# A change to a kernel

A Trainium2 kernel in raw Bass. Each change is traced through the code before it is run; then its result is given, and at the end why.

## The inputs

From the reference program:

~~~python
kernel_name = 'mk_metaformer_d1_conv_nhwc128_9d13c5'
~~~

The reference program's inputs, by name, type and shape:

~~~text
x: float32 [4, 256, 128, 128]
L0_conv_wq: float32 [256, 256]
L0_conv_wk: float32 [256, 256]
L0_conv_wv: float32 [256, 256]
L0_conv_wo: float32 [256, 256]
L0_conv_rq: float32 [16, 16, 128, 128]
L0_conv_rk: float32 [16, 16, 128, 128]
L0_conv_rv: float32 [16, 16, 128, 128]
L0_conv_Gq: float32 [16, 1, 1, 1]
L0_conv_Gk: float32 [16, 1, 1, 1]
L0_conv_Gv1: float32 [16, 1, 1, 1]
L0_conv_Gv2: float32 [16, 1, 1, 1]
L0_ffn_gate_w: float32 [64, 128]
L0_ffn_gate_b: float32 [64]
L0_ffn_weight1: float32 [64, 129, 512]
L0_ffn_weight2: float32 [64, 513, 128]
~~~

## The kernel

This version passes the check below. Parts that the changes do not touch are left out, as marked.

~~~python
from contextlib import ExitStack
import concourse.bass as bass
from concourse import mybir
P = 128
ALU = mybir.AluOpType
ACT = mybir.ActivationFunctionType
BF16 = mybir.dt.bfloat16
F32 = mybir.dt.float32
U32 = mybir.dt.uint32
AX_X = mybir.AxisListType.X
N, C, H, W = 4, 256, 128, 128
NH = 16
HD = C // NH
PIX = H * W
CHALF = C // P
EXPERTS, TOPK, HID = 64, 8, 512
CONV_EPS, TOKEN_EPS = 1e-6, 1e-5
ROOT = float(C) ** -0.25
BANK = 512
LARGEST = 3.4e38
class Scope:
    def __init__(self, nc, ctx, phase):
        self.nc, self.ctx, self.phase = nc, ctx, phase
    def sb(self, name, shape, dt=F32):
        return self.ctx.enter_context(self.nc.sbuf_tensor(f"{self.phase}_{name}", shape, dt))
    def ps(self, name, shape, dt=F32):
        return self.ctx.enter_context(self.nc.psum_tensor(f"{self.phase}_{name}", shape, dt))
    def sem(self, name):
        return self.ctx.enter_context(self.nc.semaphore(f"{self.phase}_{name}"))
# ... lines 30 to 34 left out
def prepare(nc, d):
    with ExitStack() as ctx:
# ... lines 37 to 47 left out
        ident_zero, ident_ready = s.sem("ident_zero"), s.sem("ident_ready")
        w_loaded, gains_loaded = s.sem("w_loaded"), s.sem("gains_loaded")
        w_scaled, w_turned, w_copied, stored_w = s.sem("w_scaled"), s.sem("w_turned"), s.sem("w_copied"), s.sem("stored_w")
        rv_loaded = [s.sem(f"rv_loaded{u}") for u in range(2)]
        rv_turned, rv_copied = s.sem("rv_turned"), s.sem("rv_copied")
        rv_stored = [s.sem(f"rv_stored{u}") for u in range(2)]
        block = ctx.enter_context(nc.Block())
        @block.sync
        def _(sp):
            for m, name in enumerate(("wq", "wk", "wv", "wo")):
                sp.dma_start(w_in[:, m], d[name].rearrange("(a o) c -> o a c", a=CHALF)).then_inc(w_loaded, 16)
            for a in range(CHALF):
                for g in range(P // HD):
                    sp.dma_start(gain_v[g * HD:(g + 1) * HD, a:a + 1],
                                 d["Gv1"][a * (NH // CHALF) + g].rearrange("a b c -> a (b c)").to_broadcast([HD, 1])).then_inc(gains_loaded, 16)
            sp.dma_start(gain_rv[:, :], d["Gv2"].rearrange("h b c e -> (b c e) h").to_broadcast([P, HD])).then_inc(gains_loaded, 16)
            for t, name in enumerate(("Gq", "Gk")):
                sp.dma_start(gain_r[:, t:t + 1], d[name].rearrange("h b c e -> h (b c e)")).then_inc(gains_loaded, 16)
            with sp.Fori(0, NH // 2) as i:
                for u in range(2):
                    sp.wait_ge(rv_turned, 4 * (2 * i + u) + 4)
                    for j in (0, W // 2):
                        sp.dma_start(rv_in[u][j:j + W // 2, :, :], d["rv"][:, bass.ds(2 * i + u, 1), j:j + W // 2].rearrange("c h j w -> (h j) c w")).then_inc(rv_loaded[u], 16)
# ... lines 71 to 78 left out
        def _(act):
            with act.Fori(0, NH // 2) as i:
                for u in range(2):
                    act.wait_ge(rv_copied, 4 * (2 * i + u) + 8)
                    act.dma_start(d["rv_t"][bass.ds(2 * i + u, 1)].rearrange("h w x -> (h w) x"),
                                  rv_out[u][:, :, :].rearrange("w j c -> w (j c)")).then_inc(rv_stored[u], 16)
            for u in range(2):
                act.wait_ge(rv_stored[u], 16 * (NH // 2 + 1))
        @block.vector
        def _(dve):
# ... lines 89 to 91 left out
            dve.wait_ge(gains_loaded, 16 * (CHALF * (P // HD) + 3))
# ... lines 93 to 102 left out
            with dve.Fori(0, NH // 2) as i:
# ... lines 104 to 116 left out
        def _(pe):
# ... lines 118 to 127 left out
            with pe.Fori(0, NH // 2) as i:
                for u in range(2):
                    pe.wait_ge(rv_loaded[u], 32 * i + 32)
# ... lines 131 to 135 left out
ROWS = 8
# ... lines 137 to 139 left out
class LayerNorm:
    TICKS = 8
    def __init__(self, s, eps):
# ... lines 143 to 146 left out
        self.tick, self.squared, self.rooted = s.sem("ln_tick"), s.sem("ln_squared"), s.sem("ln_rooted")
# ... lines 148 to 152 left out
    def centre(self, dve, x, k):
        tick, base = self.tick, self.TICKS * k
        dve.wait_ge(tick, base + 2)
        return dve.tensor_tensor(self.xc[:, :, :], x, self.mean[:, :].unsqueeze(2).broadcast_to([P, GROUPS, W]), ALU.add)
# ... lines 157 to 168 left out
    def scale(self, dve, out, k):
# ... lines 170 to 179 left out
        return dve.tensor_tensor(out, self.xc[:, :, :], self.inv[:, :].unsqueeze(2).broadcast_to([P, GROUPS, W]), ALU.mult)
# ... lines 181 to 188 left out
def project(nc, d):
    with ExitStack() as ctx:
# ... lines 191 to 194 left out
        w_qk = s.sb("w_qk", [P, CHALF, NH, 2, HD])
        w_v = s.sb("w_v", [P, CHALF, C])
        qk_out = [s.sb(f"qk_out{u}", [P, 4, CHUNK]) for u in range(2)]
        v_out = [s.sb(f"v_out{u}", [P, NH, ROWS, HD]) for u in range(2)]
        qk_ps = s.ps("qk_ps", [P, 4, BANK])
        v_ps = s.ps("v_ps", [P, 4, BANK])
        ln = LayerNorm(s, CONV_EPS)
        w_loaded = s.sem("w_loaded")
        x_loaded = [s.sem(f"x_loaded{u}") for u in range(2)]
        centred, xn_ready = s.sem("centred"), s.sem("xn_ready")
        qk_done, qk_read = s.sem("qk_done"), s.sem("qk_read")
        v_done, v_read = s.sem("v_done"), s.sem("v_read")
        stored = [s.sem(f"stored{u}") for u in range(2)]
        v_stored = [s.sem(f"v_stored{u}") for u in range(2)]
# ... lines 209 to 211 left out
        def _(sp):
            for m in range(2):
                for a in range(CHALF):
                    sp.dma_start(w_qk[:, a, :, m, :], d["w_t"][m, a * P:(a + 1) * P, :].rearrange("c (h e) -> c h e", h=NH)).then_inc(w_loaded, 16)
            sp.dma_start(w_v[:, :, :], d["w_t"][2].rearrange("(a c) o -> c a o", a=CHALF)).then_inc(w_loaded, 16)
            sp.sem_inc(centred, 2)
            with sp.Fori(0, N) as n:
                with sp.Fori(0, H // ROWS // 2) as i:
                    for u in range(2):
                        k = n * (H // ROWS) + i * 2 + u
                        sp.wait_ge(centred, k + 1)
                        for a in range(CHALF):
                            sp.dma_start(x[u][:, a * ROWS:(a + 1) * ROWS, :].rearrange("c i w -> c (i w)"),
                                         x_in[bass.ds(n, 1), :, a, bass.ds((i * 2 + u) * CHUNK, CHUNK)].rearrange("n c x -> (n c) x")).then_inc(x_loaded[u], 16)
        @block.vector
        def _(dve):
            dve.sem_inc(v_done, 8)
            def body(k, u, first, last):
                def normalise(m, v):
# ... lines 231 to 234 left out
                    dve.wait_ge(v_done, 4 * m + 4)
                    ln.scale(dve, xn[v][:, :, :].rearrange("c a (i w) -> c (a i) w", w=W), m).then_inc(xn_ready, 1)
                if first:
# ... lines 238 to 242 left out
        def _(act):
            act.sem_inc(v_read, 4)
            act.sem_inc(qk_read, 4)
            for u in range(2):
                act.sem_inc(stored[u], 16)
                act.sem_inc(v_stored[u], 16)
            def body(k, u, first, last):
                def value(b):
                    act.wait_ge(v_done, 4 * k + b + 9)
                    if b == 0:
                        act.wait_ge(v_stored[u], 8 * k - 8 * u + 16)
                    act.activation(v_out[u][:, :, 2 * b:2 * b + 2, :].rearrange("w h i c -> w i h c"),
                                   v_ps[:, b].rearrange("w (i h c) -> w i h c", i=2, h=NH), ACT.Copy).then_inc(v_read, 1)
                def store(m, v):
                    act.wait_ge(qk_read, TILES * m + TILES + 4)
                    act.dma_start(d["qk"][:, bass.ds(m * CHUNK, CHUNK)].rearrange("(t o) x -> o t x", t=4), qk_out[v][:, :, :]).then_inc(stored[v], 16)
                    act.wait_ge(v_read, 4 * m + 8)
                    act.dma_start(d["v_t"][:, :, bass.ds(m * ROWS, ROWS), :].rearrange("h w i c -> w h (i c)"),
                                  v_out[v][:, :, :, :].rearrange("w h i c -> w h (i c)")).then_inc(v_stored[v], 16)
                if first:
# ... lines 263 to 265 left out
                for j in range(TILES):
                    act.wait_ge(qk_done, TILES * k + j + 1)
                    at = (j // 4) * BANK
                    act.activation(qk_out[u][:, j % 4, at:at + BANK], qk_ps[:, j % 4], ACT.Copy).then_inc(qk_read, 1)
                    if j == 1 and not first:
                        store(k - 1, 1 - u)
# ... lines 272 to 279 left out
                value(3)
                if last:
                    store(k, u)
            pipelined(act, NCHUNK, body)
            for u in range(2):
                act.wait_ge(stored[u], 16 * (NCHUNK // 2 + 1))
                act.wait_ge(v_stored[u], 16 * (NCHUNK // 2 + 1))
        @block.tensor
        def _(pe):
            pe.wait_ge(w_loaded, 80)
            with pe.Fori(0, NCHUNK // 2) as i:
                for u in range(2):
                    k = 2 * i + u
                    pe.wait_ge(xn_ready, k + 1)
                    for sub in range(2):
                        for j in range(4):
                            pe.wait_ge(qk_read, TILES * k + 4 * sub + j + 1)
                            for a in range(CHALF):
                                last = pe.matmul(qk_ps[:, j], w_qk[:, a, 4 * j:4 * j + 4].rearrange("c h t e -> c (h t e)"), xn[u][:, a, sub * BANK:(sub + 1) * BANK],
                                                 start=a == 0, stop=a == CHALF - 1)
                            last.then_inc(qk_done, 1)
                        for b in (2 * sub, 2 * sub + 1):
                            pe.wait_ge(v_read, 4 * k + b + 1)
                            for r in range(2):
                                row = 2 * b + r
                                for a in range(CHALF):
                                    last = pe.matmul(v_ps[:, b, r * C:(r + 1) * C], xn[u][:, a, row * W:(row + 1) * W], w_v[:, a, :],
                                                     start=a == 0, stop=a == CHALF - 1)
                            last.then_inc(v_done, 1)
IU = 64
HU = H // IU
UPH = N * HU
UNITS = NH * UPH
BUFS = 4
G = 4
# ... lines 315 to 325 stand in the diff
        s = Scope(nc, ctx, "att")
        rs = s.sb("rs", [P, JG, W])
        gain = s.sb("gain", [P, 1])
# ... lines 329 to 362 stand in the diff
            att_v_out = d["att_v"].rearrange("n c (i w) -> n c i w", w=W)
            def load_relative(h, a):
                for g in range(G):
                    for t in range(2):
                        at = slice(32 * g + HD * t, 32 * g + HD * t + HD)
                        j = g * JG + a * (JG // 2)
                        sp.dma_start(rs[at, a * (JG // 2):(a + 1) * (JG // 2), :].rearrange("c j w -> c (j w)"),
                                     tables[t][:, bass.ds(h, 1), j:j + JG // 2, :].rearrange("c h j w -> (c h) (j w)")).then_inc(rs_loaded[a], 16)
            def load_gain(h):
                for g in range(G):
                    for t in range(2):
                        at = slice(32 * g + HD * t, 32 * g + HD * t + HD)
                        sp.dma_start(gain[at, :], d["gain_t"][t, bass.ds(h, 1)].to_broadcast([HD, 1])).then_inc(gain_loaded, 16)
            def load_qk(h, k):
                pixel = (k // HU) * PIX + (k % HU) * IU * W
                for g in range(G):
                    sp.dma_start(qk[k % 2][32 * g:32 * g + 32, :, :],
                                 d["qk"][bass.ds(h * 32, 32), pixel:pixel + IU * W].rearrange("r (i w) -> r i w", w=W)[:, :, g * JG:(g + 1) * JG]).then_inc(qk_loaded[k % 2], 16)
            def load_own(h, k, half):
                pixel = (k // HU) * PIX + (k % HU) * IU * W + half * HROWS * W
                for t in range(2):
                    for g in range(G):
# ... lines 385 to 406 stand in the diff
                return (h, k + ahead) if k + ahead < UPH else (h + 1, k + ahead - UPH)
            def unit(h, k, u, started, left):
# ... lines 409 to 437 stand in the diff
            for k in range(2):
                load_qk(0, k)
            for half in range(2):
                load_own(0, 0, half)
            for k in range(UPH):
# ... lines 443 to 548 stand in the diff
            def read_relative(u, v, t):
                act.wait_ge(rel_done, ROUNDS * u + t + 1)
                if t == 0:
                    later(act, r_done, FILLS * (u - BUFS + 1))
# ... lines 553 to 559 stand in the diff
                for r in range(PR):
# ... lines 561 to 626 stand in the diff
                    dve.wait_ge(rel_read, ROUNDS * u + ROUNDS)
# ... lines 628 to 667 stand in the diff
            def scale_relative(h, a):
                half = slice(a * (JG // 2), (a + 1) * (JG // 2))
                pool.wait_ge(rs_loaded[a], 128 * h + 128)
# ... lines 671 to 685 stand in the diff
            with pool.Fori(0, NH - 1) as h:
                head(h, False)
            head(NH - 1, True)
def combine(nc, d):
    with ExitStack() as ctx:
        s = Scope(nc, ctx, "comb")
        PER = H // ROWS
        sum_v = [s.sb(f"sum_v{u}", [P, CHALF, CHUNK]) for u in range(2)]
        sum_r = [s.sb(f"sum_r{u}", [P, CHALF, STORES_R, ROWS, JT]) for u in range(2)]
        x = [s.sb(f"x{u}", [P, CHALF, CHUNK]) for u in range(2)]
        att = [s.sb(f"att{u}", [P, CHALF, CHUNK]) for u in range(2)]
        x1 = [s.sb(f"x1{u}", [P, CHALF, CHUNK]) for u in range(2)]
        tn = [s.sb(f"tn{u}", [P, GROUPS, W]) for u in range(2)]
        tnt = s.sb("tnt", [P, 4, BANK])
        logits = s.sb("logits", [P, P, H])
        wo = s.sb("wo", [P, CHALF, C])
        gate = s.sb("gate", [EXPERTS, W])
        gate_t = s.sb("gate_t", [P, EXPERTS])
        gate_b = s.sb("gate_b", [P, 1])
        ident = s.sb("ident", [P, P])
        top = s.sb("top", [P, TOPK])
        top_at = s.sb("top_at", [P, TOPK], U32)
        neg = s.sb("neg", [P, 1])
        expsum = s.sb("expsum", [P, 1])
        y_ps = s.ps("y_ps", [P, 4, BANK])
        t_ps = s.ps("t_ps", [P, 2, BANK])
        l_ps = s.ps("l_ps", [P, 2, BANK])
        ln = LayerNorm(s, TOKEN_EPS)
        consts_loaded, ident_zero, ident_ready, gate_turned, gate_ready = (s.sem(n) for n in ("consts_loaded", "ident_zero", "ident_ready", "gate_turned", "gate_ready"))
        loaded = [s.sem(f"loaded{u}") for u in range(2)]
        att_ready, y_done, x1_ready, centred, tn_ready = (s.sem(n) for n in ("att_ready", "y_done", "x1_ready", "centred", "tn_ready"))
        turned, tnt_ready, l_done, l_ready = (s.sem(n) for n in ("turned", "tnt_ready", "l_done", "l_ready"))
        x1_stored = [s.sem(f"x1_stored{u}") for u in range(2)]
        cleared, topped, found, negated, summed, cand_stored = (s.sem(n) for n in ("cleared", "topped", "found", "negated", "summed", "cand_stored"))
        block = ctx.enter_context(nc.Block())
        x_in, x1_out = (d[n].rearrange("n (a c) i w -> n c a (i w)", a=CHALF) for n in ("x", "out"))
        DMAS = 2 + 2 + 2
        def images(eng, body, after=None):
# ... lines 724 to 734 left out
        def _(sp):
# ... lines 736 to 739 left out
            with sp.Fori(0, N) as n:
                with sp.Fori(0, PER // 2) as i:
                    for u in range(2):
                        at = 2 * i + u
                        k = n * PER + at
                        sp.wait_ge(att_ready, 2 * k + 2)
                        for a in range(CHALF):
                            sp.dma_start(sum_v[u][:, a, :], d["att_v"].rearrange("n (a c) x -> n a c x", a=CHALF)[bass.ds(n, 1), a, :, bass.ds(at * CHUNK, CHUNK)]
                                         .rearrange("n c x -> (n c) x")).then_inc(loaded[u], 16)
                            sp.dma_start(sum_r[u][:, a].rearrange("c g i j -> c g (i j)"),
                                         d["att_r"].rearrange("n (a c) g i j -> n a c g (i j)", a=CHALF)[bass.ds(n, 1), a, :, :, bass.ds(at * ROWS * JT, ROWS * JT)]
                                         .rearrange("n c g x -> (n c) g x")).then_inc(loaded[u], 16)
                        sp.wait_ge(x1_ready, 4 * k + 4)
                        for a in range(CHALF):
                            sp.dma_start(x[u][:, a, :], x_in[bass.ds(n, 1), :, a, bass.ds(at * CHUNK, CHUNK)]
# ... lines 755 to 769 left out
        def _(pe):
# ... lines 771 to 784 left out
            def body(k, u, place):
# ... lines 786 to 791 left out
                for q in range(4):
                    pe.wait_ge(tnt_ready, 4 * k + q + 1)
                    a, rows = q // 2, range(4 * (q % 2), 4 * (q % 2) + 4)
                    for r, i in enumerate(rows):
# ... lines 796 to 798 left out
                for sub in range(2):
                    pe.wait_ge(l_ready, 2 * k + sub + 1)
                    for a in range(CHALF):
                        last = pe.matmul(l_ps[a * EXPERTS:(a + 1) * EXPERTS, sub], gate_t[:, :], tnt[:, 2 * a + sub, :], start=True, stop=True,
                                         tile_position=(0, a * EXPERTS))
# ... lines 804 to 806 left out
        def _(dve):
# ... lines 808 to 810 left out
            def residual(k, u, half_k):
                for b in range(4):
# ... lines 813 to 817 left out
                    at = slice(sub * BANK, (sub + 1) * BANK)
                    dve.tensor_tensor(x1[u][:, o, at], y_ps[:, b], x[u][:, o, at], ALU.add).then_inc(x1_ready, 1)
            def body(k, u, place):
# ... lines 821 to 823 left out
                rows = x1[u][:, :, :].rearrange("c a (i w) -> c (a i) w", w=W)
                ln.mean_of(dve, rows, k)
                ln.centre(dve, rows, k).then_inc(centred, 1)
# ... lines 827 to 831 left out
            def best(n):
                dve.wait_ge(l_ready, 2 * PER * n + 2 * PER + 2)
                dve.wait_ge(cand_stored, 48 * n + 48)
                dve.memset(neg[:, :], 0.0).then_inc(cleared, 1)
                every = logits[:, :, :].rearrange("p c i -> p (c i)")
                dve.max(top[:, :], every).then_inc(topped, 1)
                dve.wait_ge(cleared, n + 1)
# ... lines 839 to 843 left out
        def _(act):
# ... lines 845 to 851 left out
            def keep(k):
                for sub in range(2):
                    act.wait_ge(l_done, 2 * k + sub + 3)
                    row = (k % PER) * ROWS + 4 * sub
                    act.activation(logits[:, :, bass.ds(row, 4)].rearrange("p c i -> p i c"), l_ps[:, sub].rearrange("p (i c) -> p i c", i=4),
                                   ACT.Identity, bias=gate_b[:, :]).then_inc(l_ready, 1)
            def body(k, u, place):
# ... lines 859 to 862 left out
                for a in range(CHALF):
                    act.dma_start(x1_out[bass.ds(k // PER, 1), :, a, bass.ds((k % PER) * CHUNK, CHUNK)].rearrange("n c x -> (n c) x"),
                                  x1[u][:, a, :]).then_inc(x1_stored[u], 16)
                for q in range(4):
# ... lines 867 to 869 left out
                    act.activation(tnt[:, q], t_ps[:, q % 2], ACT.Copy).then_inc(tnt_ready, 1)
                if place == PER - 1:
                    keep(k)
            def exponentials(n):
# ... lines 874 to 876 left out
                act.activation(every, every, ACT.Exp, bias=neg[:, :], accum_out=expsum[:, :]).then_inc(summed, 1)
                act.wait_ge(summed, n + 1)
                for name, tile in (("cand", top), ("cand_at", top_at), ("cand_sum", expsum)):
                    act.dma_start(d[name][bass.ds(n, 1)].rearrange("n p k -> (n p) k"), tile[:, :]).then_inc(cand_stored, 16)
# ... lines 881 to 885 left out
SLOTS = N * TOPK // 2
COLS = TOPK // 2
TOKENS = N * C * H
SKIP = 2 * TOKENS
def experts(nc, d):
    with ExitStack() as ctx:
# ... lines 892 to 913 left out
        rows = s.sb("rows", [P, SLOTS, W])
# ... lines 915 to 941 left out
        m = {n: s.sem(n) for n in names}
        w_loaded = [s.sem(f"w_loaded{u}") for u in range(2)]
# ... lines 944 to 946 left out
        def _(sp):
            for a in range(2):
                at = slice(a * TOPK, (a + 1) * TOPK)
                half = slice(a * EXPERTS, (a + 1) * EXPERTS)
                sp.dma_start(cand[:, :, at], d["cand"][:, half, :].rearrange("n e k -> e n k")).then_inc(m["loaded"], 16)
                sp.dma_start(cand_at[:, :, at], d["cand_at"][:, half, :].rearrange("n e k -> e n k")).then_inc(m["loaded"], 16)
                sp.dma_start(cand_sum[:, :, a:a + 1], d["cand_sum"][:, half, :].rearrange("n e k -> e n k"), allow_slow_non_contiguous=True).then_inc(m["loaded"], 16)
# ... lines 954 to 956 left out
            with sp.Fori(0, EXPERTS // GE // 2) as i:
                for u in range(2):
                    sp.wait_ge(m["out_done"], 2 * i + u + 1)
                    sp.dma_start(w1[u][:, :, :], d["weight1"][bass.ds((2 * i + u) * GE, GE), 0:W, :].rearrange("e x h -> x e h")).then_inc(w_loaded[u], 16)
                    sp.dma_start(w2[u][:, :, :], d["weight2"][bass.ds((2 * i + u) * GE, GE), 0:HID, :].rearrange("e (p c) o -> p e (c o)", c=HC)).then_inc(w_loaded[u], 16)
        @block.gpsimd
        def _(pool):
# ... lines 964 to 976 left out
            for c in range(SLOTS):
                pool.indirect_dma_start(out=rows[:, c, :], out_offset=None, in_=table,
                                        in_offset=bass.IndirectOffsetOnAxis(ap=index_u[:, c:c + 1], axis=0)).then_inc(m["gathered"], 16)
# ... lines 980 to 986 left out
        def _(dve):
# ... lines 988 to 999 left out
            dve.tensor_tensor(off[:, :, 2:], best[:, :, :], best[:, :, 0:1].broadcast_to([EXPERTS, N, TOPK]), ALU.subtract).then_inc(m["offs"], 1)
            done(dve.tensor_copy(cand_tok[:, :, :], cand_at[:, :, :]))
            for n in range(N):
                for a in range(2):
                    at = slice(a * TOPK, (a + 1) * TOPK)
# ... lines 1005 to 1014 left out
            dve.tensor_copy(spread[:, :, :], index[:, :].unsqueeze(2).broadcast_to([P, SLOTS, P])).then_inc(m["spread_ready"], 1)
# ... lines 1016 to 1028 left out
            ln.centre(dve, rows[:, :, :], 0).then_inc(m["centred"], 1)
# ... lines 1030 to 1178 left out
~~~

## The check

Each version is built for the chip and then run in the instruction-level simulator with its race detector on. The run must end, and the outputs must be finite and agree with the reference within bounds. A version can fail by a data race, a semaphore race, a deadlock, NaN or inf, wrong values, a read of memory that it has not written, or a refusal by the build. The simulator fills memory that was never written with NaN and refuses most reads of bytes that still belong to an earlier tile. The race detector takes semaphore waits and drains, with what follows from them, as order. Queue order serves between TensorE's matmuls and transposes, except in the row-tile case below; on another engine it does not order a compute instruction's write after an earlier compute instruction's read, whatever the distance. It also counts as data races, when nothing orders them, two engines on one PSUM bank and 32-partition quadrant, reads included; two matmuls from different row tiles of one tiling mode into one bank and quadrant; and two Pool instructions in which different Q7 cores both read or both write the same 16 partitions, the cores being counted from each operand's start partition. A wait on an engine's compute instruction covers its earlier compute instructions. Most reads of SBUF or PSUM bytes last written under another tensor's name are refused, padding included.

## Change 1, to the kernel above

~~~diff
--- before.py
+++ after.py
@@ -315,11 +315,14 @@
 JG = W // G
 JB = BANK // IU
 ROUNDS = JG // JB
-PR = 8
+PR = 4
 PIECES = IU // PR
+SR = 8
+SPIECES = IU // SR
 FILLS = IU // 16
 HROWS = IU // 2
-JT = JG
+JT = JG // 2
+STORES_G = JG // JT
 STORES_R = W // JT
 def attend(nc, d):
     with ExitStack() as ctx:
@@ -329,34 +332,39 @@
         qk = [s.sb(f"qk{b}", [P, IU, JG]) for b in range(2)]
         own = [s.sb(f"own{b}", [P, 2, HROWS // G, W]) for b in range(2)]
         rv = s.sb("rv", [P, W, HD])
-        vt = s.sb("vt", [P, IU, HD])
+        vt = [s.sb(f"vt{a}", [P, HROWS, HD]) for a in range(2)]
         scores = [s.sb(f"scores{v}", [P, IU, W]) for v in range(BUFS)]
-        att_v = s.sb("att_v", [P, FILLS, 4, W])
-        att_r = s.sb("att_r", [P, IU, JT])
+        att_v = [s.sb(f"att_v{a}", [P, FILLS // 2, 4, W]) for a in range(2)]
+        att_r = [s.sb(f"att_r{a}", [P, IU, JT]) for a in range(2)]
         negmax, total, inverse = ([s.sb(f"{n}{v}", [P, IU]) for v in range(BUFS)] for n in ("negmax", "total", "inverse"))
         ps = s.ps("ps", [P, 8, BANK])
         rs_loaded = [s.sem(f"rs_loaded{a}") for a in range(2)]
         rs_ready = [s.sem(f"rs_ready{a}") for a in range(2)]
         qk_loaded = [s.sem(f"qk_loaded{b}") for b in range(2)]
         own_loaded = [s.sem(f"own_loaded{b}") for b in range(2)]
-        gain_loaded, rv_loaded, v_loaded = (s.sem(n) for n in ("gain_loaded", "rv_loaded", "v_loaded"))
-        rel_done, own_done, rel_read, added = (s.sem(n) for n in ("rel_done", "own_done", "rel_read", "added"))
-        begun, exped, summed, inverted, normed = (s.sem(n) for n in ("begun", "exped", "summed", "inverted", "normed"))
-        v_done, r_done, v_read_act, v_read_dve, r_read = (s.sem(n) for n in ("v_done", "r_done", "v_read_act", "v_read_dve", "r_read"))
-        v_stored, r_stored = s.sem("v_stored"), s.sem("r_stored")
+        v_loaded = [s.sem(f"v_loaded{a}") for a in range(2)]
+        rv_loaded = [s.sem(f"rv_loaded{b}") for b in range(FILLS)]
+        gain_loaded = s.sem("gain_loaded")
+        rel_done, own_done, rel_read, begun, added = (s.sem(n) for n in ("rel_done", "own_done", "rel_read", "begun", "added"))
+        exped, summed, inverted, normed = (s.sem(n) for n in ("exped", "summed", "inverted", "normed"))
+        v_done, r_done, v_read, r_read = (s.sem(n) for n in ("v_done", "r_done", "v_read", "r_read"))
+        cleared = s.sem("cleared")
+        v_stored = [s.sem(f"v_stored{a}") for a in range(2)]
+        r_stored = [s.sem(f"r_stored{a}") for a in range(2)]
         block = ctx.enter_context(nc.Block())
         def later(eng, semaphore, value):
             if not (isinstance(value, int) and value <= 0):
                 eng.wait_ge(semaphore, value)
         def units(eng, unit):
             for u in range(BUFS):
-                unit(u, u, u == 0, False, False)
+                unit(u, u, True, True, u >= 1, u >= 2)
             with eng.Fori(1, UNITS // BUFS - 1) as i:
                 for v in range(BUFS):
-                    unit(BUFS * i + v, v, False, False, False)
+                    unit(BUFS * i + v, v, True, True, True, True)
             for v in range(BUFS):
-                unit(UNITS - BUFS + v, v, False, v == BUFS - 1, False)
-            unit(UNITS, 0, False, True, True)
+                unit(UNITS - BUFS + v, v, True, v < BUFS - 1, True, True)
+            unit(UNITS, 0, False, False, True, True)
+            unit(UNITS + 1, 1, False, False, False, True)
         @block.sync
         def _(sp):
             tables = (d["rq"], d["rk"])
@@ -385,22 +393,22 @@
                         rows = d["qk"][bass.ds(h * 32 + t * HD, HD), pixel:pixel + HROWS * W].rearrange("r (a x) -> r a x", a=HROWS // 16)
                         sp.dma_start(own[half][32 * g:32 * g + HD, t, :, :].rearrange("r (a i) w -> r a (i w)", i=4),
                                      rows[:, :, 4 * g * W:(4 * g + 4) * W]).then_inc(own_loaded[half], 16)
-            def load_v(h, k):
-                row = (k // HU) * H + (k % HU) * IU
-                sp.dma_start(vt[:, :, :].rearrange("w i c -> w (i c)"),
-                             d["v_t"][bass.ds(h, 1), :, row:row + IU, :].rearrange("h w i c -> (h w) (i c)")).then_inc(v_loaded, 16)
-            def load_rv(h):
-                sp.dma_start(rv[:, :, :].rearrange("w j c -> w (j c)"), d["rv_t"][bass.ds(h, 1)].rearrange("h w x -> (h w) x")).then_inc(rv_loaded, 16)
-            def store(h, k, u):
+            def load_v(h, k, a):
+                row = (k // HU) * H + (k % HU) * IU + a * HROWS
+                sp.dma_start(vt[a][:, :, :].rearrange("w i c -> w (i c)"),
+                             d["v_t"][bass.ds(h, 1), :, row:row + HROWS, :].rearrange("h w i c -> (h w) (i c)")).then_inc(v_loaded[a], 16)
+            def load_rv(h, b):
+                sp.dma_start(rv[:, :, :].rearrange("w (g j) c -> w g (j c)", g=G)[:, :, b * JB * HD:(b + 1) * JB * HD],
+                             d["rv_t"][bass.ds(h, 1)].rearrange("h w (g x) -> (h w) g x", g=G)[:, :, b * JB * HD:(b + 1) * JB * HD]).then_inc(rv_loaded[b], 16)
+            def store(h, k, u, a):
                 n, row = k // HU, (k % HU) * IU
-                sp.wait_ge(v_read_act, 2 * u + 2)
-                sp.wait_ge(v_read_dve, 2 * u + 2)
+                sp.wait_ge(v_read, FILLS * u + 2 * a + 2)
                 for g in range(G):
-                    sp.dma_start(att_v_out[n, bass.ds(h * HD, HD), row:row + IU, :].rearrange("c (x g) w -> c x g w", g=G)[:, :, g, :],
-                                 att_v[32 * g:32 * g + HD, :, :, :].rearrange("c b r w -> c (b r) w")).then_inc(v_stored, 16)
-                sp.wait_ge(r_read, FILLS * u + FILLS)
+                    sp.dma_start(att_v_out[n, bass.ds(h * HD, HD), row + a * HROWS:row + (a + 1) * HROWS, :].rearrange("c (x g) w -> c x g w", g=G)[:, :, g, :],
+                                 att_v[a][32 * g:32 * g + HD, :, :, :].rearrange("c b r w -> c (b r) w")).then_inc(v_stored[a], 16)
+                sp.wait_ge(r_read, FILLS * u + 2 * a + 2)
                 for g in range(G):
-                    sp.dma_start(d["att_r"][n, bass.ds(h * HD, HD), g, row:row + IU, :], att_r[32 * g:32 * g + HD, :, :]).then_inc(r_stored, 16)
+                    sp.dma_start(d["att_r"][n, bass.ds(h * HD, HD), g * STORES_G + a, row:row + IU, :], att_r[a][32 * g:32 * g + HD, :, :]).then_inc(r_stored[a], 16)
             def before(h, k, ago):
                 return (h, k - ago) if k >= ago else (h - 1, k - ago + UPH)
             def after(h, k, ahead):
@@ -409,29 +417,38 @@
                 if started >= 1:
                     sp.wait_ge(own_done, PIECES * u)
                     load_own(h, k, 1)
-                if started >= 2:
-                    store(*before(h, k, 2), u - 2)
-                if started >= 1:
-                    ph, pk = before(h, k, 1)
-                    later(sp, v_done, FILLS * (u - 1))
-                    load_v(ph, pk)
-                    if pk == 0:
-                        later(sp, r_done, FILLS * (u - 1))
-                        load_rv(ph)
                 if left >= 2:
                     sp.wait_ge(rel_done, ROUNDS * u + ROUNDS)
                     load_qk(*after(h, k, 2))
-                fresh = left >= 2 and k == UPH - 2
-                if fresh:
+                if started >= 3:
+                    store(*before(h, k, 3), u - 3, 1)
+                if started >= 2:
+                    later(sp, v_done, FILLS * (u - 2))
+                    ph, pk = before(h, k, 2)
+                    load_v(ph, pk, 1)
+                    if pk == 0:
+                        later(sp, r_done, FILLS * (u - 2))
+                        load_rv(ph, 2)
+                        load_rv(ph, 3)
+                if k == UPH - 1 and left >= 1:
+                    load_relative(h + 1, 1)
+                if k == UPH - 2 and left >= 2:
                     load_gain(h + 1)
                     sp.wait_ge(rel_done, ROUNDS * u + ROUNDS + ROUNDS // 2)
                     load_relative(h + 1, 0)
                 if left >= 1:
                     sp.wait_ge(own_done, PIECES * u + PIECES // 2)
                     load_own(*after(h, k, 1), 0)
-                if fresh:
-                    sp.wait_ge(rel_done, ROUNDS * u + 2 * ROUNDS)
-                    load_relative(h + 1, 1)
+                if started >= 2:
+                    store(*before(h, k, 2), u - 2, 0)
+                if started >= 1:
+                    ph, pk = before(h, k, 1)
+                    later(sp, v_done, FILLS * (u - 2) + FILLS // 2)
+                    load_v(ph, pk, 0)
+                    if pk == 0:
+                        later(sp, r_done, FILLS * (u - 2) + FILLS // 2)
+                        load_rv(ph, 0)
+                        load_rv(ph, 1)
             load_gain(0)
             for a in range(2):
                 load_relative(0, a)
@@ -443,106 +460,105 @@
                 unit(0, k, k, k, 2)
             with sp.Fori(1, NH - 1) as h:
                 for k in range(UPH):
-                    unit(h, k, UPH * h + k, 2, 2)
+                    unit(h, k, UPH * h + k, 3, 2)
             for k in range(UPH):
-                unit(NH - 1, k, UPH * (NH - 1) + k, 2, UPH - 1 - k)
-            store(NH - 1, UPH - 2, UNITS - 2)
+                unit(NH - 1, k, UPH * (NH - 1) + k, 3, UPH - 1 - k)
+            store(NH - 1, UPH - 3, UNITS - 3, 1)
+            sp.wait_ge(v_done, FILLS * (UNITS - 2))
+            load_v(NH - 1, UPH - 2, 1)
+            store(NH - 1, UPH - 2, UNITS - 2, 0)
+            sp.wait_ge(v_done, FILLS * (UNITS - 2) + FILLS // 2)
+            load_v(NH - 1, UPH - 1, 0)
+            store(NH - 1, UPH - 2, UNITS - 2, 1)
             sp.wait_ge(v_done, FILLS * (UNITS - 1))
-            load_v(NH - 1, UPH - 1)
-            store(NH - 1, UPH - 1, UNITS - 1)
-            sp.wait_ge(v_stored, 64 * UNITS)
-            sp.wait_ge(r_stored, 64 * UNITS)
+            load_v(NH - 1, UPH - 1, 1)
+            for a in range(2):
+                store(NH - 1, UPH - 1, UNITS - 1, a)
+            for a in range(2):
+                sp.wait_ge(v_stored[a], 64 * UNITS)
+                sp.wait_ge(r_stored[a], 64 * UNITS)
         @block.tensor
         def _(pe):
-            def relative(u, b, t):
-                if t == 0:
-                    pe.wait_ge(qk_loaded[b], 64 * (u // 2) + 64)
-                    later(pe, r_read, FILLS * (u - 2))
-                    later(pe, v_read_act, 2 * (u - 2))
-                    later(pe, v_read_dve, 2 * (u - 2))
-                else:
-                    pe.wait_ge(rel_read, ROUNDS * u + t)
-                if t % (ROUNDS // 2) == 0:
-                    pe.wait_ge(rs_ready[t // (ROUNDS // 2)], u // UPH + 1)
-                for jj in range(JB):
-                    for g in range(G):
-                        last = pe.matmul(ps[:, 4 + g, jj * IU:(jj + 1) * IU], rs[32 * g:32 * g + 32, t * JB + jj, :],
-                                         qk[b][32 * g:32 * g + 32, :, t * JB + jj], start=True, stop=True, tile_position=(32 * g, 0))
-                last.then_inc(rel_done, 1)
+            def relative(u, b, t, quarters):
+                if 0 in quarters:
+                    if t == 0:
+                        pe.wait_ge(qk_loaded[b], 64 * (u // 2) + 64)
+                    if t % (ROUNDS // 2) == 0:
+                        pe.wait_ge(rs_ready[t // (ROUNDS // 2)], u // UPH + 1)
+                    later(pe, rel_read, ROUNDS * u + t)
+                for x in quarters:
+                    for jj in range(x * JB // 4, (x + 1) * JB // 4):
+                        for g in range(G):
+                            last = pe.matmul(ps[:, 2 + g, jj * IU:(jj + 1) * IU], rs[32 * g:32 * g + 32, t * JB + jj, :],
+                                             qk[b][32 * g:32 * g + 32, :, t * JB + jj], start=True, stop=True, tile_position=(32 * g, 0))
+                if 3 in quarters:
+                    last.then_inc(rel_done, 1)
             def own_scores(u, p):
-                half, block16 = p // (PIECES // 2), (p % (PIECES // 2)) // 2
+                half, g = p // (PIECES // 2), p % G
                 if p % (PIECES // 2) == 0:
                     pe.wait_ge(own_loaded[half], 128 * u + 128)
                 later(pe, added, PIECES * u + p - 1)
-                for r in range(4):
-                    for gg in range(2):
-                        g = 2 * (p % 2) + gg
-                        at = block16 * 4 + r
-                        last = pe.matmul(ps[:, g, r * W:(r + 1) * W], own[half][32 * g:32 * g + HD, 1, at, :], own[half][32 * g:32 * g + HD, 0, at, :],
-                                         start=True, stop=True, tile_position=(32 * g, 0))
+                for r in range(PR):
+                    at = (p // G) % (HROWS // 16) * PR + r
+                    last = pe.matmul(ps[:, p % 2, r * W:(r + 1) * W], own[half][32 * g:32 * g + HD, 1, at, :], own[half][32 * g:32 * g + HD, 0, at, :],
+                                     start=True, stop=True, tile_position=(32 * g, 0))
                 last.then_inc(own_done, 1)
-            def sums_with_v(u, v, b, bank):
-                if b == 0:
-                    pe.wait_ge(v_loaded, 16 * u + 16)
-                pe.wait_ge(normed, PIECES * u + 2 * b + 2)
-                for r in range(4):
+            def sums_with_v(u, v, b, quarters):
+                if 0 in quarters:
+                    if b % (FILLS // 2) == 0:
+                        pe.wait_ge(v_loaded[b // (FILLS // 2)], 16 * u + 16)
+                    pe.wait_ge(normed, SPIECES * u + 2 * b + 2)
+                    later(pe, v_read, FILLS * u + b)
+                for r in quarters:
                     for g in range(G):
                         i = 16 * b + 4 * r + g
-                        last = pe.matmul(ps[32 * g:32 * g + HD, bank, r * W:(r + 1) * W], vt[:, i, :], scores[v][:, i, :],
+                        last = pe.matmul(ps[32 * g:32 * g + HD, 6, r * W:(r + 1) * W], vt[i // HROWS][:, i % HROWS, :], scores[v][:, i, :],
                                          start=True, stop=True, tile_position=(0, 32 * g))
-                last.then_inc(v_done, 1)
-            def sums_with_r(u, v, b, bank):
-                if b == 0:
-                    pe.wait_ge(rv_loaded, (u // UPH) * 16 + 16)
-                    pe.wait_ge(normed, PIECES * u + PIECES)
-                for jj in range(JB):
-                    for g in range(G):
-                        last = pe.matmul(ps[32 * g:32 * g + HD, bank, jj * IU:(jj + 1) * IU], rv[:, g * JG + b * JB + jj, :], scores[v][:, :, g * JG + b * JB + jj],
-                                         start=True, stop=True, tile_position=(0, 32 * g))
-                last.then_inc(r_done, 1)
-            def unit(u, v, first, last, gone):
-                ahead, o = not last, (v + 1) % 2
-                if not gone:
-                    own_scores(u, 0)
-                    if isinstance(u, int) and u < 2:
-                        pe.wait_ge(rel_read, ROUNDS * (u + 1))
+                if 3 in quarters:
+                    last.then_inc(v_done, 1)
+            def sums_with_r(u, v, b, quarters):
+                if 0 in quarters:
+                    pe.wait_ge(rv_loaded[b], (u // UPH) * 16 + 16)
+                    if b == 0:
+                        pe.wait_ge(normed, SPIECES * u + SPIECES)
+                    later(pe, r_read, FILLS * u + b)
+                for x in quarters:
+                    for jj in range(x * JB // 4, (x + 1) * JB // 4):
+                        for g in range(G):
+                            j = g * JG + b * JB + jj
+                            last = pe.matmul(ps[32 * g:32 * g + HD, 7, jj * IU:(jj + 1) * IU], rv[:, j, :], scores[v][:, :, j],
+                                             start=True, stop=True, tile_position=(0, 32 * g))
+                if 3 in quarters:
+                    last.then_inc(r_done, 1)
+            def unit(u, v, now, ahead, late, sums):
+                b, o = (v - 2) % BUFS, (v + 1) % 2
+                for t in range(FILLS):
+                    if now:
+                        own_scores(u, 4 * t)
                     if ahead:
-                        relative(u + 1, o, 0)
-                    own_scores(u, 1)
+                        relative(u + 1, o, t, (0, 1))
+                    if sums:
+                        sums_with_v(u - 2, b, t, (0, 1))
+                    if now:
+                        own_scores(u, 4 * t + 1)
                     if ahead:
-                        relative(u + 1, o, 1)
-                    own_scores(u, 2)
-                    own_scores(u, 3)
+                        relative(u + 1, o, t, (2,))
+                    if sums:
+                        sums_with_r(u - 2, b, t, (0,))
+                        sums_with_v(u - 2, b, t, (2, 3))
+                    if now:
+                        own_scores(u, 4 * t + 2)
                     if ahead:
-                        relative(u + 1, o, 2)
-                    own_scores(u, 4)
-                    own_scores(u, 5)
-                    if ahead:
-                        relative(u + 1, o, 3)
-                    own_scores(u, 6)
-                    own_scores(u, 7)
-                if not first:
-                    b = (v - 1) % BUFS
-                    if ahead:
-                        pe.wait_ge(rel_read, ROUNDS * (u + 2))
-                    else:
-                        pe.wait_ge(v_read_act, 2 * (u - 1))
-                        pe.wait_ge(v_read_dve, 2 * (u - 1))
-                        pe.wait_ge(r_read, FILLS * (u - 1))
-                    sums_with_v(u - 1, b, 0, 4)
-                    sums_with_r(u - 1, b, 0, 5)
-                    sums_with_r(u - 1, b, 1, 6)
-                    sums_with_v(u - 1, b, 1, 7)
-                    pe.wait_ge(v_read_act, 2 * (u - 1) + 1)
-                    sums_with_v(u - 1, b, 2, 4)
-                    pe.wait_ge(r_read, FILLS * (u - 1) + 1)
-                    sums_with_r(u - 1, b, 2, 5)
-                    pe.wait_ge(r_read, FILLS * (u - 1) + 2)
-                    sums_with_r(u - 1, b, 3, 6)
-                    pe.wait_ge(v_read_dve, 2 * (u - 1) + 1)
-                    sums_with_v(u - 1, b, 3, 7)
+                        relative(u + 1, o, t, (3,))
+                    if sums:
+                        sums_with_r(u - 2, b, t, (1, 2))
+                    if now:
+                        own_scores(u, 4 * t + 3)
+                    if sums:
+                        sums_with_r(u - 2, b, t, (3,))
+            pe.wait_ge(cleared, 1)
             for t in range(ROUNDS):
-                relative(0, 0, t)
+                relative(0, 0, t, (0, 1, 2, 3))
             units(pe, unit)
         @block.scalar
         def _(act):
@@ -553,7 +569,7 @@
                     later(act, v_done, FILLS * (u - BUFS + 1))
                 for gg in range(2):
                     last = act.activation(scores[v][:, :, :].rearrange("w i (g j) -> w i g j", g=G)[:, :, 2 * gg:2 * gg + 2, t * JB:(t + 1) * JB],
-                                          ps[:, 4 + 2 * gg:4 + 2 * gg + 2, :].rearrange("w g (j i) -> w i g j", i=IU), ACT.Copy)
+                                          ps[:, 2 + 2 * gg:4 + 2 * gg, :].rearrange("w g (j i) -> w i g j", i=IU), ACT.Copy)
                 last.then_inc(rel_read, 1)
             def exp_piece(u, v, p):
                 act.wait_ge(added, PIECES * u + p + 1)
@@ -561,66 +577,40 @@
                     i = p * PR + r
                     last = act.activation(scores[v][:, i, :], scores[v][:, i, :], ACT.Exp, bias=negmax[v][:, i:i + 1], scale=-1.0)
                 last.then_inc(exped, 1)
-            def read_v(u, b, bank):
-                act.wait_ge(v_done, FILLS * u + b + 1)
-                if b == 0:
-                    later(act, v_stored, 64 * u)
-                act.activation(att_v[:, b].rearrange("p r w -> p (r w)"), ps[:, bank, :], ACT.Copy).then_inc(v_read_act, 1)
-            def read_r(u, b, bank):
+            def read_r(u, b):
                 act.wait_ge(r_done, FILLS * u + b + 1)
-                if b == 0:
-                    later(act, r_stored, 64 * u)
-                act.activation(att_r[:, :, b * JB:(b + 1) * JB], ps[:, bank, :].rearrange("p (j i) -> p i j", i=IU), ACT.Copy).then_inc(r_read, 1)
-            def unit(u, v, first, last, gone):
-                b, o = (v - 1) % BUFS, (v + 1) % BUFS
-                if not first:
-                    exp_piece(u - 1, b, 6)
-                if not last:
-                    read_relative(u + 1, o, 0)
-                if not first:
-                    exp_piece(u - 1, b, 7)
-                if not last:
-                    read_relative(u + 1, o, 1)
-                if not gone:
-                    exp_piece(u, v, 0)
-                if not last:
-                    read_relative(u + 1, o, 2)
-                if not gone:
-                    exp_piece(u, v, 1)
-                if not last:
-                    read_relative(u + 1, o, 3)
-                if not gone:
-                    exp_piece(u, v, 2)
-                    exp_piece(u, v, 3)
-                if not first:
-                    read_v(u - 1, 0, 4)
-                    read_r(u - 1, 0, 5)
-                if not gone:
-                    exp_piece(u, v, 4)
-                if not first:
-                    read_r(u - 1, 1, 6)
-                    read_v(u - 1, 2, 4)
-                if not gone:
-                    exp_piece(u, v, 5)
-                if not first:
-                    read_r(u - 1, 2, 5)
-                    read_r(u - 1, 3, 6)
+                if b % 2 == 0:
+                    later(act, r_stored[b // 2], 64 * u)
+                act.activation(att_r[b // 2][:, :, (b % 2) * JB:(b % 2 + 1) * JB], ps[:, 7, :].rearrange("p (j i) -> p i j", i=IU), ACT.Copy).then_inc(r_read, 1)
+            BEHIND = 2
+            def unit(u, v, now, ahead, late, sums):
+                for p in range(PIECES):
+                    if p < BEHIND:
+                        if late:
+                            exp_piece(u - 1, (v - 1) % BUFS, PIECES - BEHIND + p)
+                    elif now:
+                        exp_piece(u, v, p - BEHIND)
+                    if p % 4 == 3:
+                        if ahead:
+                            read_relative(u + 1, (v + 1) % BUFS, p // 4)
+                        if sums:
+                            read_r(u - 2, p // 4)
             for t in range(ROUNDS):
                 read_relative(0, 0, t)
             units(act, unit)
         @block.vector
         def _(dve):
-            def sums(u, v, p):
-                rows = slice(p * PR, (p + 1) * PR)
-                dve.wait_ge(exped, PIECES * u + p + 1)
+            def sums_of(u, v, k):
+                rows = slice(k * SR, (k + 1) * SR)
+                dve.wait_ge(exped, PIECES * u + 2 * k + 2)
                 dve.tensor_reduce(total[v][:, rows], scores[v][:, rows, :], AX_X, ALU.add).then_inc(summed, 1)
-                dve.wait_ge(summed, PIECES * u + p + 1)
+                dve.wait_ge(summed, SPIECES * u + k + 1)
                 dve.reciprocal(inverse[v][:, rows], total[v][:, rows]).then_inc(inverted, 1)
-            def read_v(u, b, bank):
+            def read_v(u, b):
                 dve.wait_ge(v_done, FILLS * u + b + 1)
-                if b == 1:
-                    later(dve, v_stored, 64 * u)
-                dve.tensor_copy(att_v[:, b].rearrange("p r w -> p (r w)"), ps[:, bank, :]).then_inc(v_read_dve, 1)
+                if b % 2 == 0:
+                    later(dve, v_stored[b // 2], 64 * u)
+                dve.tensor_copy(att_v[b // 2][:, b % 2].rearrange("p r w -> p (r w)"), ps[:, 6, :]).then_inc(v_read, 1)
             def add_and_largest(u, v, p):
                 dve.wait_ge(own_done, PIECES * u + p + 1)
                 if p == 0:
@@ -628,40 +618,23 @@
                 dve.sem_inc(begun, 1)
                 for r in range(PR):
                     i = p * PR + r
-                    last = dve.tensor_tensor_reduce(out=scores[v][:, i, :], in0=ps[:, 2 * (p % 2) + r // 4, (r % 4) * W:(r % 4 + 1) * W], in1=scores[v][:, i, :],
+                    last = dve.tensor_tensor_reduce(out=scores[v][:, i, :], in0=ps[:, p % 2, r * W:(r + 1) * W], in1=scores[v][:, i, :],
                                                     scale=-1.0, scalar=LARGEST, op0=ALU.add, op1=ALU.min, accum_out=negmax[v][:, i:i + 1])
                 last.then_inc(added, 1)
-            def unit(u, v, first, last, gone):
-                b = (v - 1) % BUFS
-                if not first:
-                    sums(u - 1, b, 4)
-                if not gone:
-                    add_and_largest(u, v, 0)
-                    add_and_largest(u, v, 1)
-                if not first:
-                    sums(u - 1, b, 5)
-                if not gone:
-                    add_and_largest(u, v, 2)
-                    add_and_largest(u, v, 3)
-                if not first:
-                    sums(u - 1, b, 6)
-                if not gone:
-                    add_and_largest(u, v, 4)
-                    add_and_largest(u, v, 5)
-                if not first:
-                    sums(u - 1, b, 7)
-                if not gone:
-                    add_and_largest(u, v, 6)
-                    add_and_largest(u, v, 7)
-                    sums(u, v, 0)
-                    sums(u, v, 1)
-                if not first:
-                    read_v(u - 1, 1, 7)
-                if not gone:
-                    sums(u, v, 2)
-                    sums(u, v, 3)
-                if not first:
-                    read_v(u - 1, 3, 7)
+            BEHIND = 2
+            def unit(u, v, now, ahead, late, sums):
+                for p in range(PIECES):
+                    if now:
+                        add_and_largest(u, v, p)
+                    if sums and p % 4 == 2:
+                        read_v(u - 2, p // 4)
+                    if p % 2 == 1:
+                        k = p // 2 - BEHIND
+                        if k >= 0 and now:
+                            sums_of(u, v, k)
+                        elif k < 0 and late:
+                            sums_of(u - 1, (v - 1) % BUFS, SPIECES + k)
+            dve.memset(ps[:, 6:8, :], 0.0).then_inc(cleared, 1)
             units(dve, unit)
         @block.gpsimd
         def _(pool):
@@ -671,15 +644,17 @@
                 pool.wait_ge(gain_loaded, 128 * h + 128)
                 pool.tensor_tensor(rs[:, half, :], rs[:, half, :], gain[:, :].unsqueeze(2).broadcast_to([P, JG // 2, W]), ALU.mult).then_inc(rs_ready[a], 1)
             def normalise(u, v, p):
-                rows = slice(p * PR, (p + 1) * PR)
-                pool.wait_ge(inverted, PIECES * u + p + 1)
-                pool.tensor_tensor(scores[v][:, rows, :], scores[v][:, rows, :], inverse[v][:, rows].unsqueeze(2).broadcast_to([P, PR, W]),
+                rows = slice(p * SR, (p + 1) * SR)
+                pool.wait_ge(inverted, SPIECES * u + p + 1)
+                pool.tensor_tensor(scores[v][:, rows, :], scores[v][:, rows, :], inverse[v][:, rows].unsqueeze(2).broadcast_to([P, SR, W]),
                                    ALU.mult).then_inc(normed, 1)
             def head(h, last):
                 for k in range(UPH):
-                    for p in range(PIECES):
-                        if k == UPH - 2 and not last and p in (2, 4):
-                            scale_relative(h + 1, p // 2 - 1)
+                    for p in range(SPIECES):
+                        if k == UPH - 2 and not last and p == 6:
+                            scale_relative(h + 1, 0)
+                        if k == UPH - 1 and not last and p == 2:
+                            scale_relative(h + 1, 1)
                         normalise(UPH * h + k, k % BUFS, p)
             for a in range(2):
                 scale_relative(0, a)
~~~

### Trace

**Step 1. Hunks in order.**
- Constants: PR 8→4 (PIECES 16), new SR=8 (SPIECES 8), JT 32→16, STORES_G=2, STORES_R 8. Others: JG 32, JB 8, ROUNDS 4, FILLS 4, HROWS 32, UPH 8, UNITS 128.
- Buffers: `vt`, `att_v`, `att_r` each split in two. Semaphores `v_loaded`, `v_stored`, `r_stored` are split by half and `rv_loaded` by fill; `v_read` replaces two; `cleared` is new.
- `units`: flags now/ahead/late/sums, with two trailing units 128 and 129.
- SP: half loads and stores, reordered; `load_relative(h+1, 1)` moves to k=7; a new tail.
- PE: own scores in banks 0-1, relative in 2-5, v sums in 6, r sums in 7, interleaved in quarters.
- ACT: reads banks 2-5 and 7. DVE: reads 0-1 and 6, and clears 6-7. Pool: SR rows, with the scaling at (k=6, p=6) and (k=7, p=2).

**Step 2. Space and shapes.** vt is 2×2 KiB where it was 4. att_v is 2×4 KiB where it was 8. att_r is 2·64·16·4 = 8 KiB where it was 8. The total does not grow. `sum_r` in combine is 8·8·16 against 4·8·32 elements, also equal. The `att_r` DRAM declaration and the lines that add `sum_r` are left out; the printed combine lines use only STORES_R and JT.

**Step 3. Indices.**
- Own piece p covers rows 4p..4p+3. `load_own` puts row a·16+4g+i of a half at partition group g, slot 4a+i. For p=13: half 1, g=1, (13//4)%2=1, slots 4..7, hence rows 32+16+4=52=4·13. Right.
- v sums: i=16b+4r+g, `vt[i // HROWS]` equals `vt[b//2]`. The store maps local row 4x+g with x=4(b%2)+r. Right.
- r: j=32g+8b+jj = 16(2g+a)+8(b%2)+jj with a=b//2, matching `g * STORES_G + a`.
- `load_rv` slices 128 of 512 elements per g, i.e. j=8b..8b+7, on both sides. Right.

**Step 4. Is the idle half of each quadrant in banks 6 and 7 unwritten?** Each sum writes `ps[32 * g:32 * g + HD, ...]`, 16 of 32 partitions, while DVE and ACT copy all 128. Relative matmuls no longer fill those banks. `dve.memset(ps[:, 6:8, :], 0.0).then_inc(cleared, 1)` covers both banks under the same tensor, and PE begins with `pe.wait_ge(cleared, 1)`. ACT reads bank 7 only after r_done, which follows that wait. By the Trainium skill's PSUM page, `first_mm` clears bits and not data, so the zeros stay. A 4-byte write by VectorE to PSUM is legal.

**Step 5. Bank conflicts and row tiles.** Relative row tile g always goes to bank 2+g. Own pieces p and p-2 share bank p%2 from different row tiles; `later(pe, added, PIECES * u + p - 1)` demands that pieces through p-2 are already read by DVE, so the two are ordered by semaphore. For u=0, p=2 the wait is 1; for p=0 of u=1 it is 15, i.e. piece 14 of unit 0 is out of bank 0. Sums use column tiles at row 0 in banks 6 and 7, where nothing else writes after the memset. Refills wait `v_read` 4u+b and `r_read` 4u+b; relative round t waits `rel_read` 4u+t. Each bank has one writer and one reader in alternation.

**Step 6. Buffer reuse on scores, total, inverse, negmax.** `read_relative(u+1, 0)` waits v_done and r_done 4(u-2), all sums of unit u-3, the last user of that slot. These sums waited normed, which followed inverted, summed, exped and added. DVE touches the slot again only after rel_read 4u+4 at p=0, so its writes over earlier reads on its own engine and on ACT and Pool are ordered. `sums_of(u,k)` waits exped 16u+2k+2: k=5 needs 12, k=7 needs 16, covering rows 8k..8k+7. Summed and inverted advance in unit order, since k=6,7 run at p=1 and p=3 of the next unit.

**Step 7. SP loads against readers.**
- `load_v(.., 1)` for unit u-2 follows v_done 4(u-2), the end of unit u-3. `load_v(.., 0)` for u-1 follows 4(u-2)+2, fills 0 and 1 of u-2. Both free the right half.
- rv 2,3 follow r_done 4(u-2) and rv 0,1 follow 4(u-2)+2, when pk is 0. At u=1 and u=2 the values -2 and 0 are skipped and the buffers are fresh.
- `load_relative(h+1, 1)` prints no wait of its own. At k=7 the flag left is 2 in every head where it runs, so `sp.wait_ge(rel_done, ROUNDS * u + ROUNDS)` stands before it: all rounds of unit (h,7) are done, the last readers of that half.
- `load_gain(h+1)` follows the same wait at k=6; relative rounds there waited both rs_ready, hence both scalings that read gain.

**Step 8. Stores.** `store(u,a)` waits v_read and r_read 4u+2a+2. Refills wait `v_stored[a]` and `r_stored[a]` 64u, four DMAs of 16 each. The next store on a semaphore is issued only after a read that followed the full count, so two batches never overlap on one semaphore.

**Step 9. Can the head change deadlock?** PE in unit (h,7), t=0 needs rs_ready[0]. Pool scales half 0 before normalise p=6 of unit 6, after p=5, which needs sums k=5 at DVE p=15 of unit 6; PE has issued own piece 15 by then. SP's load needs rel_done 4u+6, PE unit 6 t=1. At t=2 PE needs rs_ready[1]: Pool must pass normalise 0 and 1 of unit 7, from DVE p=5 and p=7, needing own pieces through 7 and read_v fill 1, all issued in t=0,1. SP reaches that load needing only unit u-1 results and the earlier SP unit, whose last waits are t=1 values. No cycle.

**Step 10. A middle trip.** In PE unit u, t: v_done precedes own 4t+2, and DVE's `read_v` comes after adding piece 4t+2. rel_done precedes own 4t+3 and r_done follows it; ACT reads both at p=4t+3 after exp 4t+1. Own 4t+3 needs only pieces through 4t+1 added. `read_v(u,2)` needs v_stored[1] of u-1, stored at the start of SP unit u+2; `read_v(u,0)` needs the store in SP unit u+1. Both precede.

**Step 11. The ends.** Unit 128 sums 126 with slot (0-2)%4=2; unit 129 sums 127 with slot 3. After SP unit 127, v halves (125,1) and (126,0) are loaded. The tail loads (126,1) after v_done 504, (127,0) after 506, (127,1) after 508, with stores between that need only finished fills. Every half is stored once per unit, giving 64·128 for the final waits.

**Step 12. Weighing.** No fault remains. The riskiest access is the full-bank copy from banks 6 and 7, closed by the `memset` and `pe.wait_ge(cleared, 1)`; next is the early reload of the second table half, closed by the rel_done wait before `load_qk`. The left-out combine lines are the residual doubt. The forecast is a pass.

Verdict before the run: it passes the check (chance of passing: 88 in 100).

### Result

The version passed the check. It also gave the right result on a Trainium2 chip.

## Why change 1 passed

A near version read memory that it had not written, or went out of bounds:

~~~text
RuntimeError: Attempt to read data for psum tensor att_ps (id: 5) accessed memory that's potentially conflicting with
  - proj_v_ps (line 27, 
~~~

From that version to this one:

~~~diff
--- before.py
+++ after.py
@@ -349,4 +349,5 @@
         exped, summed, inverted, normed = (s.sem(n) for n in ("exped", "summed", "inverted", "normed"))
         v_done, r_done, v_read, r_read = (s.sem(n) for n in ("v_done", "r_done", "v_read", "r_read"))
+        cleared = s.sem("cleared")
         v_stored = [s.sem(f"v_stored{a}") for a in range(2)]
         r_stored = [s.sem(f"r_stored{a}") for a in range(2)]
@@ -556,4 +557,5 @@
                     if sums:
                         sums_with_r(u - 2, b, t, (3,))
+            pe.wait_ge(cleared, 1)
             for t in range(ROUNDS):
                 relative(0, 0, t, (0, 1, 2, 3))
@@ -633,4 +635,5 @@
                         elif k < 0 and late:
                             sums_of(u - 1, (v - 1) % BUFS, SPIECES + k)
+            dve.memset(ps[:, 6:8, :], 0.0).then_inc(cleared, 1)
             units(dve, unit)
         @block.gpsimd
~~~

The weakest place is the unwritten half of each 32-partition quadrant in banks 6 and 7. Both sums write only `ps[32 * g:32 * g + HD, ...]`, 16 partitions of 32. Yet DVE copies `ps[:, 6, :]` and ACT copies `ps[:, 7, :]` over all 128 partitions.

In the earlier kernel `relative` wrote `ps[:, 4 + g, ...]`, 128 partitions of banks 4 to 7, before the sums reused those banks, so every byte had been written under `att_ps`. The change moves `relative` to `2 + g`, banks 2 to 5, and banks 6 and 7 lose that cover.

The near version has no `memset`. Its message says a read of `att_ps` met bytes conflicting with `proj_v_ps`, the four-bank `v_ps` of `project`. The cut text does not name the reading instruction; the DVE or ACT full-bank copy is likely.

`dve.memset(ps[:, 6:8, :], 0.0).then_inc(cleared, 1)` writes both banks under the right name, and `pe.wait_ge(cleared, 1)` keeps the matmuls behind it. That wait alone, removed from this version, was not run. The deciding rule is the check's: most reads of bytes last written under another tensor's name are refused. The zeros survive because, by the Trainium skill's PSUM page, `first_mm` clears bits and not data.

The trace in hindsight. Step 4 decided it: it found that the sums write 16 of 32 partitions, that relative matmuls no longer fill banks 6 and 7, and that the `memset` with its wait covers them. It did not name the earlier tenant, `proj_v_ps`.



Step 2 left open the `att_r` declaration and the combine lines that add `sum_r`, which are left out; the pass settles that they fit STORES_R 8 and JT 16. It also bears out step 9, that the table reloads close no cycle, and step 11, that the tail serves units 126 and 127.

To carry over. When a change moves matmul outputs to other PSUM banks, list for each bank the partitions still written under that tensor and compare them with the partitions its evacuation copies read. Bytes that only the moved matmul used to cover and that those copies still read need a new writer, ordered before the first read.
